# Six small embedding tables held on chip and looked up by one-hot matmul, with set-up buffers sharing space with h1 and h2

A Trainium2 kernel in raw Bass, reviewed for correctness before it was run.

## The reference

~~~python
import numpy as np
import jax
import jax.numpy as jnp
def _softmax(x, axis=-1):
    return jax.nn.softmax(x, axis=axis)
def _gelu(x):
    return jax.nn.gelu(x, approximate=True)
def _silu(x):
    return jax.nn.silu(x)
def _sigmoid(x):
    return jax.nn.sigmoid(x)
def _layernorm(x, axis=-1, eps=1e-05):
    m = jnp.mean(x, axis=axis, keepdims=True)
    v = jnp.var(x, axis=axis, keepdims=True)
    return (x - m) / jnp.sqrt(v + eps)
def _scatter_add(tgt, idx, src, axis=0):
    return tgt.at[idx].add(src)
def _segment_sum(src, seg, n):
    return jax.ops.segment_sum(src, seg, n)
kernel_name = 'mk_dlrm_tower_d1_rec_r8_0c508f'
def setup_inputs(seed: int=0):
    np.random.seed(seed)
    _w = jnp.asarray
    def _rec_inputs():
        import jax
        import jax.numpy as jnp
        _tk = jax.random.key(seed)
        ids = jnp.stack([jax.random.randint(jax.random.fold_in(_tk, 200 + f), (2048,), 0, v, jnp.int32) for f, v in enumerate([12500, 12500, 1250, 1000, 125000, 1000, 1000, 1000, 1250, 1250, 12500, 12500, 12500, 1250, 12500, 1250, 1250, 1000, 1000, 1250, 1250, 1000, 12500, 1000, 12500, 1250])], axis=1)
        tbl_0 = 0.05 * jax.random.normal(jax.random.fold_in(_tk, 500 + 0), (12500, 128), jnp.float32)
        tbl_1 = 0.05 * jax.random.normal(jax.random.fold_in(_tk, 500 + 1), (12500, 128), jnp.float32)
        tbl_2 = 0.05 * jax.random.normal(jax.random.fold_in(_tk, 500 + 2), (1250, 128), jnp.float32)
        tbl_3 = 0.05 * jax.random.normal(jax.random.fold_in(_tk, 500 + 3), (1000, 128), jnp.float32)
        tbl_4 = 0.05 * jax.random.normal(jax.random.fold_in(_tk, 500 + 4), (125000, 128), jnp.float32)
        tbl_5 = 0.05 * jax.random.normal(jax.random.fold_in(_tk, 500 + 5), (1000, 128), jnp.float32)
        tbl_6 = 0.05 * jax.random.normal(jax.random.fold_in(_tk, 500 + 6), (1000, 128), jnp.float32)
        tbl_7 = 0.05 * jax.random.normal(jax.random.fold_in(_tk, 500 + 7), (1000, 128), jnp.float32)
        tbl_8 = 0.05 * jax.random.normal(jax.random.fold_in(_tk, 500 + 8), (1250, 128), jnp.float32)
        tbl_9 = 0.05 * jax.random.normal(jax.random.fold_in(_tk, 500 + 9), (1250, 128), jnp.float32)
        tbl_10 = 0.05 * jax.random.normal(jax.random.fold_in(_tk, 500 + 10), (12500, 128), jnp.float32)
        tbl_11 = 0.05 * jax.random.normal(jax.random.fold_in(_tk, 500 + 11), (12500, 128), jnp.float32)
        tbl_12 = 0.05 * jax.random.normal(jax.random.fold_in(_tk, 500 + 12), (12500, 128), jnp.float32)
        tbl_13 = 0.05 * jax.random.normal(jax.random.fold_in(_tk, 500 + 13), (1250, 128), jnp.float32)
        tbl_14 = 0.05 * jax.random.normal(jax.random.fold_in(_tk, 500 + 14), (12500, 128), jnp.float32)
        tbl_15 = 0.05 * jax.random.normal(jax.random.fold_in(_tk, 500 + 15), (1250, 128), jnp.float32)
        tbl_16 = 0.05 * jax.random.normal(jax.random.fold_in(_tk, 500 + 16), (1250, 128), jnp.float32)
        tbl_17 = 0.05 * jax.random.normal(jax.random.fold_in(_tk, 500 + 17), (1000, 128), jnp.float32)
        tbl_18 = 0.05 * jax.random.normal(jax.random.fold_in(_tk, 500 + 18), (1000, 128), jnp.float32)
        tbl_19 = 0.05 * jax.random.normal(jax.random.fold_in(_tk, 500 + 19), (1250, 128), jnp.float32)
        tbl_20 = 0.05 * jax.random.normal(jax.random.fold_in(_tk, 500 + 20), (1250, 128), jnp.float32)
        tbl_21 = 0.05 * jax.random.normal(jax.random.fold_in(_tk, 500 + 21), (1000, 128), jnp.float32)
        tbl_22 = 0.05 * jax.random.normal(jax.random.fold_in(_tk, 500 + 22), (12500, 128), jnp.float32)
        tbl_23 = 0.05 * jax.random.normal(jax.random.fold_in(_tk, 500 + 23), (1000, 128), jnp.float32)
        tbl_24 = 0.05 * jax.random.normal(jax.random.fold_in(_tk, 500 + 24), (12500, 128), jnp.float32)
        tbl_25 = 0.05 * jax.random.normal(jax.random.fold_in(_tk, 500 + 25), (1250, 128), jnp.float32)
        _rk = jax.random.fold_in(_tk, 7)
        r_dense_features = -0.000520686 + 1.00062 * jax.random.normal(jax.random.fold_in(_rk, 101), (2048, 128), jnp.float32)
        W_top1 = 0.0405887 * jax.random.normal(jax.random.fold_in(_tk, 801), (607, 512), jnp.float32)
        W_top2 = 0.0441942 * jax.random.normal(jax.random.fold_in(_tk, 802), (512, 256), jnp.float32)
        W_top3 = 0.0625 * jax.random.normal(jax.random.fold_in(_tk, 803), (256, 1), jnp.float32)
        b_top1 = jnp.zeros((512,), jnp.float32)
        b_top2 = jnp.zeros((256,), jnp.float32)
        return (r_dense_features, ids, tbl_0, tbl_1, tbl_2, tbl_3, tbl_4, tbl_5, tbl_6, tbl_7, tbl_8, tbl_9, tbl_10, tbl_11, tbl_12, tbl_13, tbl_14, tbl_15, tbl_16, tbl_17, tbl_18, tbl_19, tbl_20, tbl_21, tbl_22, tbl_23, tbl_24, tbl_25, W_top1, b_top1, W_top2, b_top2, W_top3)
    r_dense_features, ids, tbl_0, tbl_1, tbl_2, tbl_3, tbl_4, tbl_5, tbl_6, tbl_7, tbl_8, tbl_9, tbl_10, tbl_11, tbl_12, tbl_13, tbl_14, tbl_15, tbl_16, tbl_17, tbl_18, tbl_19, tbl_20, tbl_21, tbl_22, tbl_23, tbl_24, tbl_25, W_top1, b_top1, W_top2, b_top2, W_top3 = _rec_inputs()
    def _L0_rec_setup():
        import jax, jax.numpy as jnp
        import numpy as np
        F = 26
        N = F + 1
        _TRIU_I, _TRIU_J = np.triu_indices(N, k=1)
        key = jax.random.key(seed)
        k1, k2 = jax.random.split(key)
        B, D = (2048, 128)
        dense_features = jax.random.normal(k1, (B, D), dtype=jnp.float32)
        sparse_features = jax.random.normal(k2, (B, F, D), dtype=jnp.float32)
        return {'dense_features': dense_features, 'sparse_features': sparse_features}
    _L0_rec_all = _L0_rec_setup()
    _L0_rec_in = {k: v for k, v in _L0_rec_all.items() if k in ()}
    del _L0_rec_all
    return {'r_dense_features': r_dense_features, 'ids': ids, 'tbl_0': tbl_0, 'tbl_1': tbl_1, 'tbl_2': tbl_2, 'tbl_3': tbl_3, 'tbl_4': tbl_4, 'tbl_5': tbl_5, 'tbl_6': tbl_6, 'tbl_7': tbl_7, 'tbl_8': tbl_8, 'tbl_9': tbl_9, 'tbl_10': tbl_10, 'tbl_11': tbl_11, 'tbl_12': tbl_12, 'tbl_13': tbl_13, 'tbl_14': tbl_14, 'tbl_15': tbl_15, 'tbl_16': tbl_16, 'tbl_17': tbl_17, 'tbl_18': tbl_18, 'tbl_19': tbl_19, 'tbl_20': tbl_20, 'tbl_21': tbl_21, 'tbl_22': tbl_22, 'tbl_23': tbl_23, 'tbl_24': tbl_24, 'tbl_25': tbl_25, 'W_top1': W_top1, 'b_top1': b_top1, 'W_top2': W_top2, 'b_top2': b_top2, 'W_top3': W_top3}
def reference(r_dense_features, ids, tbl_0, tbl_1, tbl_2, tbl_3, tbl_4, tbl_5, tbl_6, tbl_7, tbl_8, tbl_9, tbl_10, tbl_11, tbl_12, tbl_13, tbl_14, tbl_15, tbl_16, tbl_17, tbl_18, tbl_19, tbl_20, tbl_21, tbl_22, tbl_23, tbl_24, tbl_25, W_top1, b_top1, W_top2, b_top2, W_top3):
    import jax
    import jax.numpy as jnp
    def _L0_rec_ref(dense_features, sparse_features):
        import jax, jax.numpy as jnp
        import numpy as np
        F = 26
        N = F + 1
        _TRIU_I, _TRIU_J = np.triu_indices(N, k=1)
        combined = jnp.concatenate([dense_features[:, None, :], sparse_features], axis=1)
        interactions = jnp.einsum('bnd,bmd->bnm', combined, combined)
        interactions_flat = interactions[:, _TRIU_I, _TRIU_J]
        return jnp.concatenate([dense_features, interactions_flat], axis=1)
    e = jnp.stack([tbl_0[ids[:, 0]], tbl_1[ids[:, 1]], tbl_2[ids[:, 2]], tbl_3[ids[:, 3]], tbl_4[ids[:, 4]], tbl_5[ids[:, 5]], tbl_6[ids[:, 6]], tbl_7[ids[:, 7]], tbl_8[ids[:, 8]], tbl_9[ids[:, 9]], tbl_10[ids[:, 10]], tbl_11[ids[:, 11]], tbl_12[ids[:, 12]], tbl_13[ids[:, 13]], tbl_14[ids[:, 14]], tbl_15[ids[:, 15]], tbl_16[ids[:, 16]], tbl_17[ids[:, 17]], tbl_18[ids[:, 18]], tbl_19[ids[:, 19]], tbl_20[ids[:, 20]], tbl_21[ids[:, 21]], tbl_22[ids[:, 22]], tbl_23[ids[:, 23]], tbl_24[ids[:, 24]], tbl_25[ids[:, 25]]], axis=1)
    z = _L0_rec_ref(r_dense_features, e)
    z = z.reshape(z.shape[0], -1)
    h = jnp.concatenate([z, r_dense_features], axis=1)
    h = jnp.maximum(h @ W_top1 + b_top1, 0.0)
    h = jnp.maximum(h @ W_top2 + b_top2, 0.0)
    y = h @ W_top3
    return y
_drawn_inputs = setup_inputs
def setup_inputs(seed=0):
    import zlib
    import numpy as np
    out = dict(_drawn_inputs(seed))
    spreads = {'b_top1': (0.0, 0.1), 'b_top2': (0.0, 0.1)}
    factors = {}
    for name, (base, spread) in spreads.items():
        noise = np.random.default_rng([zlib.crc32(name.encode()), seed]).standard_normal(out[name].shape)
        drawn = base * np.exp(spread * noise) if base else spread * noise
        out[name] = jnp.asarray(drawn.astype(out[name].dtype))
    for name, factor in factors.items():
        out[name] = (out[name] * factor).astype(out[name].dtype)
    return out
~~~

## The kernel before

This version passed the check below.

~~~python
from contextlib import ExitStack
import concourse.bass as bass
from concourse import mybir
def dlrm_tower(nc, dense, ids, tables, w_top1, b_top1, w_top2, b_top2, w_top3, out):
    fp32, i32 = mybir.dt.float32, mybir.dt.int32
    ALU, ACT = mybir.AluOpType, mybir.ActivationFunctionType
    P = 128
    B, D = dense.shape
    F = len(tables)
    N = F + 1
    H1, H2 = w_top2.shape
    PAIRS = N * (N - 1) // 2
    SLOTS = 32
    QUAD = P // SLOTS
    TILES = 4
    SUPER = TILES * P
    STEPS = B // SUPER
    GROUPS = SUPER // QUAD
    G_TILE = P // QUAD
    BANK = 512
    TB = BANK // P
    BATCHES = [range(n, min(n + TB, N)) for n in range(0, N, TB)]
    NB = len(BATCHES)
    GB = BANK // (QUAD * N)
    NG = G_TILE // GB
    ROWS = [range(j, min(j + TB, N - 1)) for j in range(0, N - 1, TB)]
    CH = 3
    PC = PAIRS // CH
    O1, O2 = H1 // P, H2 // P
    TURN, GRAM, FLIP, MLP = range(4)
    PER_STEP = [TILES * NB, TILES * NG, len(ROWS) + CH, O1 + O2 + 1]
    def pair_at(j):
        return j * (N - 1) - j * (j - 1) // 2
    def share(ring, n, engine):
        return (n + 1 - engine) // 2
    ctx = ExitStack()
    with ctx:
        def sb(name, shape, dt=fp32):
            return ctx.enter_context(nc.sbuf_tensor(name, shape, dt))
        def sem(name):
            return ctx.enter_context(nc.semaphore(name))
        emb = [sb(f"emb{t}", [P, N, D]) for t in range(TILES)]
        idx = [sb(f"idx{t}", [P, F], i32) for t in range(TILES)]
        feats = [sb(f"feats{i}", [P, P, SLOTS]) for i in range(2)]
        denseT = sb("denseT", [P, QUAD, GROUPS])
        gram = sb("gram", [P, GROUPS, N])
        pairs = sb("pairs", [P, QUAD, PAIRS])
        pairsT = sb("pairsT", [P, CH, SUPER])
        h1 = sb("h1", [P, O1, SUPER])
        h2 = sb("h2", [P, O2, SUPER])
        y = sb("y", [P, STEPS, QUAD])
        w1_dense = sb("w1_dense", [P, H1])
        w1_again = sb("w1_again", [P, H1])
        w1_pairs = sb("w1_pairs", [P, CH, H1])
        w2 = sb("w2", [P, O1, H2])
        w3 = sb("w3", [P, O2])
        b1 = sb("b1", [P, O1])
        b2 = sb("b2", [P, O2])
        ident = sb("ident", [P, P])
        bank = [[ctx.enter_context(nc.psum_tensor(f"{name}{i}", [P, BANK], fp32)) for i in range(2)]
                for name in ("ps_turn", "ps_gram", "ps_flip", "ps_mlp")]
        s_weights = sem("s_weights")
        s_blank = sem("s_blank")
        s_ident = sem("s_ident")
        s_zeroed = sem("s_zeroed")
        s_w1_dense = sem("s_w1_dense")
        s_idx = [sem(f"s_idx{t}") for t in range(TILES)]
        s_dense = [sem(f"s_dense{t}") for t in range(TILES)]
        s_rows = [[sem(f"s_rows{t}_{k}") for k in range(NB)] for t in range(TILES)]
        filled = [sem(f"filled_{name}") for name in ("turn", "gram", "flip", "mlp")]
        taken = [[sem(f"taken_{name}_{by}") for by in ("vector", "scalar")]
                 for name in ("turn", "gram", "flip", "mlp")]
        s_begun = sem("s_begun")
        s_out = sem("s_out")
        N_WEIGHTS = 7
        def wait(eng, semaphore, s, per_step, n):
            if not isinstance(s, int) or s * per_step + n > 0:
                eng.wait_ge(semaphore, s * per_step + n)
        def gathers(k):
            return 16 * sum(n > 0 for n in BATCHES[k])
        def all_steps(eng, step):
            step(0)
            with eng.Fori(1, STEPS) as s:
                step(s)
        block = ctx.enter_context(nc.Block())
        @block.sync
        def _(sp):
            def load(t, row):
                sp.dma_start(idx[t][:, :], ids[bass.ds(row, P), :]).then_inc(s_idx[t], 16)
                sp.dma_start(emb[t][:, 0, :], dense[bass.ds(row, P), :]).then_inc(s_dense[t], 16)
            for t in range(TILES):
                load(t, t * P)
            with sp.Fori(0, STEPS - 1) as s:
                for t in range(TILES):
                    sp.wait_ge(filled[TURN], s * PER_STEP[TURN] + (t + 1) * NB)
                    load(t, (s + 1) * SUPER + t * P)
            sp.wait_ge(taken[MLP][0], STEPS * share(MLP, PER_STEP[MLP], 0))
            sp.dma_start(out.rearrange("(s g q) o -> g s (q o)", s=STEPS, q=QUAD), y[:, :, :]).then_inc(s_out, 16)
            sp.wait_ge(s_out, 16)
        @block.gpsimd
        def _(pool):
            pool.memset(ident[:, :], 0.0).then_inc(s_blank, 1)
            pool.wait_ge(s_blank, 1)
            pool.affine_select(out=ident[:, :], in_=ident[:, :], compare_op=ALU.not_equal, fill=1.0,
                               base=0, pattern=[[-1, P]], channel_multiplier=1).then_inc(s_ident, 1)
            def step(s):
                for t in range(TILES):
                    pool.wait_ge(s_idx[t], 16 * (s + 1))
                    for k, batch in enumerate(BATCHES):
                        wait(pool, filled[TURN], s, PER_STEP[TURN], t * NB + k + 1 - PER_STEP[TURN])
                        pool.sem_inc(s_begun, 1)
                        for n in batch:
                            if n > 0:
                                pool.indirect_dma_start(
                                    out=emb[t][:, n, :], out_offset=None, in_=tables[n - 1][:, :],
                                    in_offset=bass.IndirectOffsetOnAxis(ap=idx[t][:, n - 1:n], axis=0),
                                ).then_inc(s_rows[t][k], 16)
            all_steps(pool, step)
        @block.tensor
        def _(pe):
            pe.wait_ge(s_ident, 1)
            def take(ring, s, i):
                wait(pe, taken[ring][i % 2], s, share(ring, PER_STEP[ring], i % 2), share(ring, i - 1, i % 2))
                return bank[ring][i % 2]
            def taken_by(ring, s, n):
                for e in range(2):
                    pe.wait_ge(taken[ring][e], s * share(ring, PER_STEP[ring], e) + share(ring, n, e))
            def turn(s, t):
                for k, batch in enumerate(BATCHES):
                    if k == 0:
                        pe.wait_ge(s_dense[t], 16 * (s + 1))
                    pe.wait_ge(s_rows[t][k], gathers(k) * (s + 1))
                    ps = take(TURN, s, t * NB + k)
                    for a, n in enumerate(batch):
                        last = pe.transpose(ps[:, a * P:(a + 1) * P], emb[t][:, n, :], ident[:, :])
                    last.then_inc(filled[TURN], 1)
            def products(s, t):
                taken_by(TURN, s, (t + 1) * NB)
                for c in range(NG):
                    ps = take(GRAM, s, t * NG + c)
                    for a in range(GB):
                        x = feats[t % 2][:, QUAD * (c * GB + a):QUAD * (c * GB + a + 1), :]
                        last = pe.matmul(ps[:, a * QUAD * N:(a + 1) * QUAD * N], x, x[:, :, 0:N],
                                         start=True, stop=True)
                    last.then_inc(filled[GRAM], 1)
            def step(s):
                for t in range(TILES):
                    turn(s, t)
                    products(s, t)
                taken_by(GRAM, s, PER_STEP[GRAM])
                for r, rows in enumerate(ROWS):
                    ps = take(FLIP, s, r)
                    for a, j in enumerate(rows):
                        last = pe.transpose(ps[:, a * P:(a + 1) * P], gram[:, :, j], ident[:, :])
                    last.then_inc(filled[FLIP], 1)
                taken_by(FLIP, s, len(ROWS))
                for c in range(CH):
                    ps = take(FLIP, s, len(ROWS) + c)
                    for q in range(QUAD):
                        last = pe.transpose(ps[0:PC, q * P:(q + 1) * P], pairs[:, q, c * PC:(c + 1) * PC],
                                            ident[:, :])
                    last.then_inc(filled[FLIP], 1)
                taken_by(FLIP, s, PER_STEP[FLIP])
                for o in range(O1):
                    if isinstance(s, int) and o == 0:
                        pe.wait_ge(s_weights, 16 * N_WEIGHTS)
                        pe.wait_ge(s_w1_dense, 1)
                    if not isinstance(s, int) and o < 2:
                        pe.wait_ge(taken[MLP][1 - o], s * share(MLP, PER_STEP[MLP], 1 - o))
                        pe.wait_ge(taken[MLP][o], s * share(MLP, PER_STEP[MLP], o))
                    ps = bank[MLP][o % 2] if o < 2 else take(MLP, s, o)
                    pe.matmul(ps[:, :], w1_dense[:, o * P:(o + 1) * P], denseT[:, :, :], start=True, stop=False)
                    for c in range(CH):
                        last = pe.matmul(ps[:, :], w1_pairs[0:PC, c, o * P:(o + 1) * P], pairsT[0:PC, c, :],
                                         start=False, stop=c == CH - 1)
                    last.then_inc(filled[MLP], 1)
                taken_by(MLP, s, O1)
                for o in range(O2):
                    ps = take(MLP, s, O1 + o)
                    for c in range(O1):
                        last = pe.matmul(ps[:, :], w2[:, c, o * P:(o + 1) * P], h1[:, c, :],
                                         start=c == 0, stop=c == O1 - 1)
                    last.then_inc(filled[MLP], 1)
                taken_by(MLP, s, O1 + O2)
                ps = take(MLP, s, O1 + O2)
                for q in range(QUAD):
                    for c in range(O2):
                        last = pe.matmul(ps[:, q:q + 1], h2[:, c, q * P:(q + 1) * P], w3[:, c:c + 1],
                                         start=c == 0, stop=c == O2 - 1)
                last.then_inc(filled[MLP], 1)
            all_steps(pe, step)
        def take_out(eng, me, copy, relu_bias, s):
            def mine(ring, first, count):
                for i in range(first, first + count):
                    if i % 2 == me:
                        wait(eng, filled[ring], s, PER_STEP[ring], i + 1)
                        yield i, i - first, bank[ring][me]
            for t in range(TILES):
                wait(eng, filled[GRAM], s, PER_STEP[GRAM], (t - 1) * NG)
                if t == 0:
                    wait(eng, filled[MLP], s, PER_STEP[MLP], O1 - PER_STEP[MLP])
                    wait(eng, filled[FLIP], s, PER_STEP[FLIP], len(ROWS) - PER_STEP[FLIP])
                for i, k, ps in mine(TURN, t * NB, NB):
                    n0, n1 = BATCHES[k][0], BATCHES[k][-1] + 1
                    if k == 0:
                        copy(denseT[:, :, t * G_TILE:(t + 1) * G_TILE],
                             ps[:, 0:P].rearrange("p (g q) -> p q g", q=QUAD))
                    copy(feats[t % 2][:, :, n0:n1],
                         ps[:, 0:(n1 - n0) * P].rearrange("p (n b) -> p b n", b=P)).then_inc(taken[TURN][me], 1)
                for i, c, ps in mine(GRAM, t * NG, NG):
                    blocks = ps[:, 0:GB * QUAD * N].rearrange("p (a q n) -> p a q n", q=QUAD, n=N)
                    g0 = t * G_TILE + c * GB
                    for q in range(QUAD):
                        last = copy(gram[SLOTS * q:SLOTS * q + N, g0:g0 + GB, :],
                                    blocks[SLOTS * q:SLOTS * q + N, :, q, :])
                    last.then_inc(taken[GRAM][me], 1)
            wait(eng, filled[FLIP], s, PER_STEP[FLIP], 0)
            for i, r, ps in mine(FLIP, 0, len(ROWS)):
                for a, j in enumerate(ROWS[r]):
                    src = ps[:, a * P:(a + 1) * P].rearrange("p (q i) -> p q i", i=SLOTS)[:, :, j + 1:N]
                    last = copy(pairs[:, :, pair_at(j):pair_at(j) + N - 1 - j], src)
                last.then_inc(taken[FLIP][me], 1)
            wait(eng, filled[MLP], s, PER_STEP[MLP], O1 - PER_STEP[MLP])
            for i, c, ps in mine(FLIP, len(ROWS), CH):
                copy(pairsT[0:PC, c, :], ps[0:PC, :]).then_inc(taken[FLIP][me], 1)
            wait(eng, filled[MLP], s, PER_STEP[MLP], 0)
            for i, o, ps in mine(MLP, 0, O1):
                relu_bias(h1[:, o, :], ps[:, :], b1[:, o:o + 1]).then_inc(taken[MLP][me], 1)
            for i, o, ps in mine(MLP, O1, O2):
                relu_bias(h2[:, o, :], ps[:, :], b2[:, o:o + 1]).then_inc(taken[MLP][me], 1)
            for i, _, ps in mine(MLP, O1 + O2, 1):
                copy(y[:, s, :] if isinstance(s, int) else y[:, bass.ds(s, 1), :],
                     ps[:, 0:QUAD]).then_inc(taken[MLP][me], 1)
        @block.vector
        def _(dve):
            for x in feats:
                dve.memset(x[:, :, N:SLOTS], 0.0).then_inc(s_zeroed, 1)
            dve.memset(gram[:, :, :], 0.0).then_inc(s_zeroed, 1)
            dve.wait_ge(s_weights, 16 * N_WEIGHTS)
            dve.tensor_tensor(w1_dense[:, :], w1_dense[:, :], w1_again[:, :], ALU.add).then_inc(s_w1_dense, 1)
            dve.wait_ge(s_zeroed, 3)
            def copy(dst, src):
                return dve.tensor_copy(dst, src)
            def relu_bias(dst, src, bias):
                return dve.tensor_scalar(dst, src, bias, 0.0, ALU.add, ALU.max)
            all_steps(dve, lambda s: take_out(dve, 0, copy, relu_bias, s))
        @block.scalar
        def _(act):
            act.dma_start(w1_dense[:, :], w_top1[0:D, :]).then_inc(s_weights, 16)
            act.dma_start(w1_again[:, :], w_top1[D + PAIRS:2 * D + PAIRS, :]).then_inc(s_weights, 16)
            act.dma_start(w1_pairs[0:PC, :, :],
                          w_top1[D:D + PAIRS, :].rearrange("(c p) n -> p c n", c=CH)).then_inc(s_weights, 16)
            act.dma_start(w2[:, :, :], w_top2.rearrange("(c p) n -> p c n", p=P)).then_inc(s_weights, 16)
            with nc.allow_non_contiguous_dma(reason="a few hundred words"):
                act.dma_start(w3[:, :], w_top3.rearrange("(c p) o -> p (c o)", p=P)).then_inc(s_weights, 16)
                act.dma_start(b1[:, :], b_top1.rearrange("(c p) -> p c", p=P)).then_inc(s_weights, 16)
                act.dma_start(b2[:, :], b_top2.rearrange("(c p) -> p c", p=P)).then_inc(s_weights, 16)
            act.wait_ge(s_zeroed, 3)
            act.wait_ge(s_weights, 16 * N_WEIGHTS)
            def copy(dst, src):
                return act.activation(dst, src, ACT.Copy)
            def relu_bias(dst, src, bias):
                return act.activation(dst, src, ACT.Relu, bias=bias)
            all_steps(act, lambda s: take_out(act, 1, copy, relu_bias, s))
def kernel(**inputs):
    import numpy as np
    import concourse.bacc as bacc
    from concourse import mybir
    from concourse.bass_utils import run_bass_kernel_spmd
    nc = bacc.Bacc("TRN2", target_bir_lowering=False, num_devices=1)
    arrays, ap = {}, {}
    for name, value in inputs.items():
        a = np.ascontiguousarray(value)
        arrays[f"in_{name}"] = a
        ap[name] = nc.dram_tensor(f"in_{name}", a.shape, mybir.dt.from_np(a.dtype), kind="ExternalInput").ap()
    batch = inputs["ids"].shape[0]
    y = nc.dram_tensor("out_y", (batch, 1), mybir.dt.float32, kind="ExternalOutput").ap()
    tables = [ap[f"tbl_{f}"] for f in range(inputs["ids"].shape[1])]
    dlrm_tower(nc, ap["r_dense_features"], ap["ids"], tables, ap["W_top1"], ap["b_top1"],
               ap["W_top2"], ap["b_top2"], ap["W_top3"], y)
    return run_bass_kernel_spmd(nc, [arrays], core_ids=[0]).results[0]["out_y"]
~~~

## The change

The change takes six 1000-row tables out of the per-row gathers. Each table is loaded once, split into three bf16 parts that together carry the fp32 value, and kept in SBUF. VectorE compares broadcast ids with row numbers to form one-hot columns, and TensorE multiplies parts by one-hots so that the transposed embedding lands in the turn ring. The staging buffers and the second copy of the dense weights borrow `h1` and `h2`, which are idle until the first MLP.

~~~diff
--- before.py
+++ after.py
@@ -1,9 +1,9 @@
 from contextlib import ExitStack
 import concourse.bass as bass
 from concourse import mybir
-def dlrm_tower(nc, dense, ids, tables, w_top1, b_top1, w_top2, b_top2, w_top3, out):
-    fp32, i32 = mybir.dt.float32, mybir.dt.int32
+def dlrm_tower(nc, dense, ids, ids_t, tables, w_top1, b_top1, w_top2, b_top2, w_top3, out):
+    fp32, bf16, i32 = mybir.dt.float32, mybir.dt.bfloat16, mybir.dt.int32
     ALU, ACT = mybir.AluOpType, mybir.ActivationFunctionType
     P = 128
     B, D = dense.shape
     F = len(tables)
@@ -17,10 +17,21 @@
     STEPS = B // SUPER
     GROUPS = SUPER // QUAD
     G_TILE = P // QUAD
     BANK = 512
+    LOCAL = 6
+    CHUNKS = 8
+    R_MAX = CHUNKS * P
+    fits = [n for n in range(1, N) if tables[n - 1].shape[0] % CHUNKS == 0 and tables[n - 1].shape[0] <= R_MAX]
+    local = sorted(sorted(fits, key=lambda n: tables[n - 1].shape[0])[:LOCAL])
+    fetched = [n for n in range(N) if n not in local]
+    RC = [tables[n - 1].shape[0] // CHUNKS for n in local]
+    PARTS = 3
     TB = BANK // P
-    BATCHES = [range(n, min(n + TB, N)) for n in range(0, N, TB)]
+    far = [fetched[a:a + TB] for a in range(0, len(fetched), TB)]
+    near = [local[a:a + (LOCAL + 1) // 2] for a in range(0, LOCAL, (LOCAL + 1) // 2)]
+    BATCHES = far[:4] + near + far[4:]
+    IS_NEAR = [b in near for b in BATCHES]
     NB = len(BATCHES)
     GB = BANK // (QUAD * N)
     NG = G_TILE // GB
     ROWS = [range(j, min(j + TB, N - 1)) for j in range(0, N - 1, TB)]
@@ -38,9 +49,13 @@
         def sb(name, shape, dt=fp32):
             return ctx.enter_context(nc.sbuf_tensor(name, shape, dt))
         def sem(name):
             return ctx.enter_context(nc.semaphore(name))
-        emb = [sb(f"emb{t}", [P, N, D]) for t in range(TILES)]
+        emb = [sb(f"emb{t}", [P, len(fetched), D]) for t in range(TILES)]
+        ids_all = [sb(f"ids_all{t}", [P, LOCAL, P], i32) for t in range(TILES)]
+        row_no = sb("row_no", [P, CHUNKS], i32)
+        is_row = sb("is_row", [P, LOCAL, CHUNKS, P], bf16)
+        parts = sb("parts", [P, LOCAL, PARTS, CHUNKS, D], bf16)
         idx = [sb(f"idx{t}", [P, F], i32) for t in range(TILES)]
         feats = [sb(f"feats{i}", [P, P, SLOTS]) for i in range(2)]
         denseT = sb("denseT", [P, QUAD, GROUPS])
         gram = sb("gram", [P, GROUPS, N])
@@ -48,10 +63,11 @@
         pairsT = sb("pairsT", [P, CH, SUPER])
         h1 = sb("h1", [P, O1, SUPER])
         h2 = sb("h2", [P, O2, SUPER])
         y = sb("y", [P, STEPS, QUAD])
+        stage = [h1[:, 2 * i:2 * i + 2, :].rearrange("p a (b d) -> p (a b) d", d=D) for i in range(2)]
+        w1_again = h2[:, 0, :]
         w1_dense = sb("w1_dense", [P, H1])
-        w1_again = sb("w1_again", [P, H1])
         w1_pairs = sb("w1_pairs", [P, CH, H1])
         w2 = sb("w2", [P, O1, H2])
         w3 = sb("w3", [P, O2])
         b1 = sb("b1", [P, O1])
@@ -69,16 +85,24 @@
         s_rows = [[sem(f"s_rows{t}_{k}") for k in range(NB)] for t in range(TILES)]
         filled = [sem(f"filled_{name}") for name in ("turn", "gram", "flip", "mlp")]
         taken = [[sem(f"taken_{name}_{by}") for by in ("vector", "scalar")]
                  for name in ("turn", "gram", "flip", "mlp")]
+        s_ids_all = [sem(f"s_ids_all{t}") for t in range(TILES)]
+        s_row_no = sem("s_row_no")
+        s_staged = [sem(f"s_staged{i}") for i in range(2)]
+        s_part = sem("s_part")
+        s_rest = sem("s_rest")
+        s_is_row = sem("s_is_row")
         s_begun = sem("s_begun")
         s_out = sem("s_out")
         N_WEIGHTS = 7
         def wait(eng, semaphore, s, per_step, n):
             if not isinstance(s, int) or s * per_step + n > 0:
                 eng.wait_ge(semaphore, s * per_step + n)
         def gathers(k):
             return 16 * sum(n > 0 for n in BATCHES[k])
+        def compared(s, t, l):
+            return s * TILES * LOCAL + t * LOCAL + l + 1
         def all_steps(eng, step):
             step(0)
             with eng.Fori(1, STEPS) as s:
                 step(s)
@@ -87,10 +111,22 @@
         def _(sp):
             def load(t, row):
                 sp.dma_start(idx[t][:, :], ids[bass.ds(row, P), :]).then_inc(s_idx[t], 16)
                 sp.dma_start(emb[t][:, 0, :], dense[bass.ds(row, P), :]).then_inc(s_dense[t], 16)
-            for t in range(TILES):
+                for l, n in enumerate(local):
+                    sp.dma_start(ids_all[t][:, l, :],
+                                 ids_t[n - 1:n, bass.ds(row, P)].to_broadcast([P, P])).then_inc(s_ids_all[t], 16)
+            def stage_table(l):
+                sp.dma_start(stage[l % 2][0:RC[l], :, :],
+                             tables[local[l] - 1].rearrange("(c p) d -> p c d", c=CHUNKS)).then_inc(s_staged[l % 2], 16)
+            load(0, 0)
+            stage_table(0)
+            stage_table(1)
+            for t in range(1, TILES):
                 load(t, t * P)
+            for l in range(2, LOCAL):
+                sp.wait_ge(s_part, PARTS * (l - 1))
+                stage_table(l)
             with sp.Fori(0, STEPS - 1) as s:
                 for t in range(TILES):
                     sp.wait_ge(filled[TURN], s * PER_STEP[TURN] + (t + 1) * NB)
                     load(t, (s + 1) * SUPER + t * P)
@@ -102,18 +138,22 @@
             pool.memset(ident[:, :], 0.0).then_inc(s_blank, 1)
             pool.wait_ge(s_blank, 1)
             pool.affine_select(out=ident[:, :], in_=ident[:, :], compare_op=ALU.not_equal, fill=1.0,
                                base=0, pattern=[[-1, P]], channel_multiplier=1).then_inc(s_ident, 1)
+            assert len(set(RC)) == 1
+            pool.iota(row_no[:, :], pattern=[[RC[0], CHUNKS]], base=0, channel_multiplier=1).then_inc(s_row_no, 1)
             def step(s):
                 for t in range(TILES):
                     pool.wait_ge(s_idx[t], 16 * (s + 1))
                     for k, batch in enumerate(BATCHES):
+                        if IS_NEAR[k]:
+                            continue
                         wait(pool, filled[TURN], s, PER_STEP[TURN], t * NB + k + 1 - PER_STEP[TURN])
                         pool.sem_inc(s_begun, 1)
                         for n in batch:
                             if n > 0:
                                 pool.indirect_dma_start(
-                                    out=emb[t][:, n, :], out_offset=None, in_=tables[n - 1][:, :],
+                                    out=emb[t][:, fetched.index(n), :], out_offset=None, in_=tables[n - 1][:, :],
                                     in_offset=bass.IndirectOffsetOnAxis(ap=idx[t][:, n - 1:n], axis=0),
                                 ).then_inc(s_rows[t][k], 16)
             all_steps(pool, step)
         @block.tensor
@@ -124,16 +164,32 @@
                 return bank[ring][i % 2]
             def taken_by(ring, s, n):
                 for e in range(2):
                     pe.wait_ge(taken[ring][e], s * share(ring, PER_STEP[ring], e) + share(ring, n, e))
+            def look_up(s, t, k):
+                ps = take(TURN, s, t * NB + k)
+                for a, n in enumerate(BATCHES[k]):
+                    l = local.index(n)
+                    if isinstance(s, int) and t == 0:
+                        pe.wait_ge(s_part, PARTS * (l + 1))
+                    pe.wait_ge(s_is_row, compared(s, t, l))
+                    for c in range(CHUNKS):
+                        for x in range(PARTS):
+                            last = pe.matmul(ps[:, a * P:(a + 1) * P], parts[0:RC[l], l, x, c, :],
+                                             is_row[0:RC[l], l, c, :], start=c == 0 and x == 0,
+                                             stop=c == CHUNKS - 1 and x == PARTS - 1)
+                last.then_inc(filled[TURN], 1)
             def turn(s, t):
                 for k, batch in enumerate(BATCHES):
+                    if IS_NEAR[k]:
+                        look_up(s, t, k)
+                        continue
                     if k == 0:
                         pe.wait_ge(s_dense[t], 16 * (s + 1))
                     pe.wait_ge(s_rows[t][k], gathers(k) * (s + 1))
                     ps = take(TURN, s, t * NB + k)
                     for a, n in enumerate(batch):
-                        last = pe.transpose(ps[:, a * P:(a + 1) * P], emb[t][:, n, :], ident[:, :])
+                        last = pe.transpose(ps[:, a * P:(a + 1) * P], emb[t][:, fetched.index(n), :], ident[:, :])
                     last.then_inc(filled[TURN], 1)
             def products(s, t):
                 taken_by(TURN, s, (t + 1) * NB)
                 for c in range(NG):
@@ -188,9 +244,9 @@
                         last = pe.matmul(ps[:, q:q + 1], h2[:, c, q * P:(q + 1) * P], w3[:, c:c + 1],
                                          start=c == 0, stop=c == O2 - 1)
                 last.then_inc(filled[MLP], 1)
             all_steps(pe, step)
-        def take_out(eng, me, copy, relu_bias, s):
+        def take_out(eng, me, copy, relu_bias, s, between=None):
             def mine(ring, first, count):
                 for i in range(first, first + count):
                     if i % 2 == me:
                         wait(eng, filled[ring], s, PER_STEP[ring], i + 1)
@@ -200,14 +256,19 @@
                 if t == 0:
                     wait(eng, filled[MLP], s, PER_STEP[MLP], O1 - PER_STEP[MLP])
                     wait(eng, filled[FLIP], s, PER_STEP[FLIP], len(ROWS) - PER_STEP[FLIP])
                 for i, k, ps in mine(TURN, t * NB, NB):
-                    n0, n1 = BATCHES[k][0], BATCHES[k][-1] + 1
+                    batch = BATCHES[k]
                     if k == 0:
                         copy(denseT[:, :, t * G_TILE:(t + 1) * G_TILE],
                              ps[:, 0:P].rearrange("p (g q) -> p q g", q=QUAD))
-                    copy(feats[t % 2][:, :, n0:n1],
-                         ps[:, 0:(n1 - n0) * P].rearrange("p (n b) -> p b n", b=P)).then_inc(taken[TURN][me], 1)
+                    cuts = [a for a in range(len(batch)) if a == 0 or batch[a] != batch[a - 1] + 1] + [len(batch)]
+                    for a0, a1 in zip(cuts, cuts[1:]):
+                        last = copy(feats[t % 2][:, :, batch[a0]:batch[a0] + a1 - a0],
+                                    ps[:, a0 * P:a1 * P].rearrange("p (n b) -> p b n", b=P))
+                    last.then_inc(taken[TURN][me], 1)
+                    if between:
+                        between(s, t, k)
                 for i, c, ps in mine(GRAM, t * NG, NG):
                     blocks = ps[:, 0:GB * QUAD * N].rearrange("p (a q n) -> p a q n", q=QUAD, n=N)
                     g0 = t * G_TILE + c * GB
                     for q in range(QUAD):
@@ -236,27 +297,53 @@
             for x in feats:
                 dve.memset(x[:, :, N:SLOTS], 0.0).then_inc(s_zeroed, 1)
             dve.memset(gram[:, :, :], 0.0).then_inc(s_zeroed, 1)
             dve.wait_ge(s_weights, 16 * N_WEIGHTS)
-            dve.tensor_tensor(w1_dense[:, :], w1_dense[:, :], w1_again[:, :], ALU.add).then_inc(s_w1_dense, 1)
+            dve.tensor_tensor(w1_dense[:, :], w1_dense[:, :], w1_again, ALU.add).then_inc(s_w1_dense, 1)
+            for l in range(LOCAL):
+                for x in range(PARTS - 1):
+                    dve.wait_ge(s_part, PARTS * l + x + 1)
+                    rest = stage[l % 2][0:RC[l], :, :]
+                    dve.tensor_tensor(rest, rest, parts[0:RC[l], l, x, :, :], ALU.subtract).then_inc(s_rest, 1)
             dve.wait_ge(s_zeroed, 3)
             def copy(dst, src):
                 return dve.tensor_copy(dst, src)
             def relu_bias(dst, src, bias):
                 return dve.tensor_scalar(dst, src, bias, 0.0, ALU.add, ALU.max)
-            all_steps(dve, lambda s: take_out(dve, 0, copy, relu_bias, s))
+            def compare(s, t, k):
+                if k not in (0, 2):
+                    return
+                if k == 0:
+                    dve.wait_ge(s_ids_all[t], 16 * LOCAL * (s + 1))
+                    if isinstance(s, int) and t == 0:
+                        dve.wait_ge(s_row_no, 1)
+                    wait(dve, filled[TURN], s, PER_STEP[TURN], (t - 1) * NB + 6)
+                half = (LOCAL + 1) // 2
+                for l in range(0, half) if k == 0 else range(half, LOCAL):
+                    dve.tensor_tensor(is_row[:, l, :, :], ids_all[t][:, l:l + 1, :].to_broadcast([P, CHUNKS, P]),
+                                      row_no[:, :].rearrange("p (c o) -> p c o", o=1).to_broadcast([P, CHUNKS, P]),
+                                      ALU.is_equal).then_inc(s_is_row, 1)
+            all_steps(dve, lambda s: take_out(dve, 0, copy, relu_bias, s, compare))
         @block.scalar
         def _(act):
             act.dma_start(w1_dense[:, :], w_top1[0:D, :]).then_inc(s_weights, 16)
-            act.dma_start(w1_again[:, :], w_top1[D + PAIRS:2 * D + PAIRS, :]).then_inc(s_weights, 16)
+            act.dma_start(w1_again, w_top1[D + PAIRS:2 * D + PAIRS, :]).then_inc(s_weights, 16)
             act.dma_start(w1_pairs[0:PC, :, :],
                           w_top1[D:D + PAIRS, :].rearrange("(c p) n -> p c n", c=CH)).then_inc(s_weights, 16)
             act.dma_start(w2[:, :, :], w_top2.rearrange("(c p) n -> p c n", p=P)).then_inc(s_weights, 16)
             with nc.allow_non_contiguous_dma(reason="a few hundred words"):
                 act.dma_start(w3[:, :], w_top3.rearrange("(c p) o -> p (c o)", p=P)).then_inc(s_weights, 16)
                 act.dma_start(b1[:, :], b_top1.rearrange("(c p) -> p c", p=P)).then_inc(s_weights, 16)
                 act.dma_start(b2[:, :], b_top2.rearrange("(c p) -> p c", p=P)).then_inc(s_weights, 16)
+            for l in range(LOCAL):
+                act.wait_ge(s_staged[l % 2], 16 * (l // 2 + 1))
+                for x in range(PARTS):
+                    if x > 0:
+                        act.wait_ge(s_rest, (PARTS - 1) * l + x)
+                    act.activation(parts[0:RC[l], l, x, :, :], stage[l % 2][0:RC[l], :, :],
+                                   ACT.Copy).then_inc(s_part, 1)
             act.wait_ge(s_zeroed, 3)
+            act.wait_ge(s_w1_dense, 1)
             act.wait_ge(s_weights, 16 * N_WEIGHTS)
             def copy(dst, src):
                 return act.activation(dst, src, ACT.Copy)
             def relu_bias(dst, src, bias):
@@ -272,10 +359,12 @@
     for name, value in inputs.items():
         a = np.ascontiguousarray(value)
         arrays[f"in_{name}"] = a
         ap[name] = nc.dram_tensor(f"in_{name}", a.shape, mybir.dt.from_np(a.dtype), kind="ExternalInput").ap()
+    arrays["in_ids_t"] = np.ascontiguousarray(np.asarray(inputs["ids"]).T)
+    ids_t = nc.dram_tensor("in_ids_t", arrays["in_ids_t"].shape, mybir.dt.int32, kind="ExternalInput").ap()
     batch = inputs["ids"].shape[0]
     y = nc.dram_tensor("out_y", (batch, 1), mybir.dt.float32, kind="ExternalOutput").ap()
     tables = [ap[f"tbl_{f}"] for f in range(inputs["ids"].shape[1])]
-    dlrm_tower(nc, ap["r_dense_features"], ap["ids"], tables, ap["W_top1"], ap["b_top1"],
+    dlrm_tower(nc, ap["r_dense_features"], ap["ids"], ids_t, tables, ap["W_top1"], ap["b_top1"],
                ap["W_top2"], ap["b_top2"], ap["W_top3"], y)
     return run_bass_kernel_spmd(nc, [arrays], core_ids=[0]).results[0]["out_y"]
~~~

## The check

The check is the build for the chip, then a run in the instruction-level simulator with its race detector on. The run must end, and the outputs must be finite and agree with the reference within bounds. The ways it can end:

A. it passes
B. a data race: two accesses to the same memory (SBUF, PSUM or DRAM) that nothing orders, a PSUM bank conflict among them
C. a semaphore race: a wait that different increments can meet, or an increment or clear that is not ordered with a wait and can change what the wait sees
D. deadlock or hang: instructions wait on each other for ever, whether the build finds the cycle, the simulator stops, or the run times out
E. NaN or inf turns up in an output or on the way
F. wrong values: finite, but they differ from the reference by more than the check allows
G. a read of memory that was never written or still holds another tile's data, or an access out of bounds
H. the build refuses the kernel: no space, an operand or instruction that the hardware rules do not allow, or a check of the builder such as low-precision accumulation
I. the chip stops the program with an error

## The review, before the run

**Shapes.** The fits are n = 4, 6, 7, 8, 18, 19, 22, 24, so `local` = [4, 6, 7, 8, 18, 19], `fetched` has 21 entries and every RC is 125. BATCHES is [0–3], [5,9,10,11], [12–15], [16,17,20,21], [4,6,7], [8,18,19], [22–25], [26]. NB is 8, PER_STEP[TURN] is 32, and all 27 columns of `feats` are covered. The `cuts` split non-consecutive batches correctly, for example 5 | 9–11.

**Space.** SBUF comes to about 190,500 bytes per partition, under the roughly 208 KiB usable. PSUM is still eight banks, and about 70 semaphores are used.

**Layout.** Table row c·125+p goes to partition p, chunk c. The iota gives 125c+p. Partitions 125–127 of `row_no` would alias the next chunk, but the matmul slices `0:RC[l]`. `parts.T @ is_row` is [d, batch], the same orientation as the transposes.

**Staging in h1 (least trusted).**
- ACT waits `s_staged[l % 2]` at 16·(l//2+1). SP restages l only after `s_part` ≥ 3(l−1), which is all three parts of table l−2.
- Part x>0 waits `s_rest` ≥ 2l+x, and VectorE waits `s_part` ≥ 3l+x+1. The two alternate strictly, so each in-place subtract is ordered against both ACT reads.
- The first `relu_bias` into `h1` follows filled[MLP]. PE reaches that only after waiting `s_part` ≥ 18 in `look_up`, so every staging read is finished. ACT's own writes also follow `s_rest` ≥ 12.

**w1_again in h2.** VectorE reads it before `s_w1_dense`. PE waits for that before the MLP, and ACT now waits for it too.

**is_row, a single buffer.**
- Filling is counted by `compared` = 24s+6t+l+1, and VectorE increments in that same order.
- Reuse waits filled[TURN] ≥ 32s+8(t−1)+6. The near batches are k=4 and k=5, so count 6 means both are done. At t=0 of a later step this is 32(s−1)+30, which is tile 3, k=5.

**ids_all.** Six DMAs give 96 per step, and the wait is `16 * LOCAL * (s + 1)`. SP reloads after filled[TURN] ≥ 32s+8(t+1). PE gets there only after all six `s_is_row` waits, so both the reads and the earlier semaphore wait come first.

**Parity.** NB is now 8, so k=0 and k=2 always belong to VectorE. `compare` therefore runs exactly twice per tile. With the old odd NB of 7 this would have failed on odd tiles.

**Deadlock.**
- `look_up` at k=4 needs l=0..2, compared after VectorE takes k=0. At k=5 it needs l=3..5, compared after k=2. VectorE waits on nothing later than filled 3 for these, so there is no cycle.
- In the prologue SP issues every tile's loads before its first `s_part` wait. The ACT, VectorE and SP handshake starts from DMAs that wait on nothing.

**Gathers.** Pool skips near batches, and PE never waits on their `s_rows`. `gathers(k)` is 48 at k=0, 64 for full batches and 16 for [26]. `emb` is indexed by `fetched.index(n)` on both sides, and dense stays at slot 0. PE sees every gather before SP reloads `idx`.

**PSUM.** Groups within a bank run one after another, each from `start` to `stop`. A later start clears bits and not data, as the Trainium skill's PSUM page states. Copies read only columns filled in that turn. `take` keeps writer and reader apart.

**Numerics.** Ids are below 1000, so fp32 compares are exact. Three bf16 parts hold an fp32 mantissa, the residual subtractions are exact, and 0/1 products accumulate in fp32. Unwritten partitions of `parts` are never read.

**Build.** The tensor_tensor with fp32 and bf16 inputs, int32 compares with bf16 output, and the broadcast row DMA with a dynamic offset are among the new forms. None breaks a stated rule. Both VectorE inputs start at partition 0, and the last dimension of every new DMA is contiguous.

Chances: A 83%, B 4%, C 2%, D 2%, E 1%, F 2%, G 1%, H 4%, I 1%.
Forecast: A.

## The result

The version passed the check.

## Why

Every new sharing of memory is ordered by a chain of waits, and the counts agree on every trip. The pass agrees with this reading. No run with a wait or a part left out is shown, so the broken variants below are all marked not run.

**Staging inside `h1`.** ACT and VectorE alternate on each table. VectorE waits with `dve.wait_ge(s_part, PARTS * l + x + 1)`, and ACT waits with `act.wait_ge(s_rest, (PARTS - 1) * l + x)`. The third part of a table therefore completes only after both subtractions. `sp.wait_ge(s_part, PARTS * (l - 1))` then lets table l overwrite the half that table l−2 used: 3 for l=2, 12 for l=5. A wait lower by one would let the DMA land while the residual for the third part is still being formed or read, which is a race (not run).

**`h1` handed to the MLP.** The last look-up of tile 0 waits `s_part` ≥ 18, and PE reaches the first MLP matmul later. ACT and VectorE write `h1` only after `filled[MLP]`, so staging is over. ACT has also passed `s_rest` ≥ 12, the last subtraction.

**`w1_again` in `h2`.** VectorE reads it before it increments `s_w1_dense`, and PE waits for that count. `h2[:, 0, :]` is later written by ring index 4, which belongs to VectorE itself.

**One `is_row` for all tiles.** PE reads it only after `pe.wait_ge(s_is_row, compared(s, t, l))`, which is 24s+6t+l+1 and matches the order of the increments. Rewriting starts after VectorE has seen `filled[TURN]` ≥ 32s+8t+1, because `mine` waits for `i + 1` at k=0. That already exceeds the explicit wait of 32s+8(t−1)+6, so the explicit wait adds no ordering. Comparing tile t+1 before VectorE has waited for tile t's k=6 would have made that wait necessary.

**Parity.** Six far batches and two near ones give NB = 8. Index t·8+k then has the parity of k on every tile, so VectorE always sees k=0 and k=2 and `compare` always runs twice. With NB = 7, as before the change, tile 1 would give k=0 and k=2 to ScalarE. `compare` would not run there, and PE would wait on `s_is_row` for ever (not run).

**`ids_all`.** Six DMAs add 96 per load, and VectorE waits for the full 96(s+1). SP reloads after tile t's eight fills, which PE finishes only after all six compares of that tile.

**Partitions 125 to 127.** There `row_no` equals row numbers of the next chunk (for the last chunk, numbers past the table), and `parts` was never written. The slices `0:RC[l]` on both matmul operands keep these partitions out. Full-height operands would have read unwritten memory (not run).

**Values.** Ids under 1000 compare exactly in fp32. The three bf16 parts carry the fp32 mantissa, and every other product in the sum is zero. Each PSUM group runs from start to stop before the next group in its bank, so a later start destroys no open sum.

**Not settled.** The bounds of the check are not shown, so whether two parts would also have passed is unknown. Nothing shown gives the speed of either version. By the byte counts, separate staging and `w1_again` buffers would bring SBUF to about 200,700 bytes, still under 208 KiB; whether the builder would accept that is not run.

## On a chip

The ordering rests on semaphore waits in the code. Between the two in-place subtractions of a table there is a wait through ACT, which matters because the Trainium skill's VectorE page reports stale same-engine reads without one. The exact rounding of ScalarE's copy from fp32 to bf16 and the speed on a chip are shown by nothing here.

## The review in hindsight

The forecast was right. The deciding step was to count each shared buffer to the end: `s_part` to 18 before `h1` is written, `s_is_row` as 24s+6t+l+1, and 96 per step for `ids_all`. The parity paragraph was the sharpest, since it found that `compare` depends on NB being even, which no assertion states.

Two places were thinner than they could be. The review gave the explicit `filled[TURN]` wait as the guard of `is_row`, although the wait in `mine` at k=0 already covers it. The deadlock paragraph also left out the entry waits of `take_out` on GRAM, MLP and FLIP. They are harmless, because PE fills those rings earlier in its own order, but that line of the argument was missing.

## What to carry to other kernels

When set-up data borrows a buffer that the main loop writes later, follow a chain of waits from the last set-up access of each engine and DMA to the first loop write, for every engine that writes it. When work hangs on particular ring indices and engines share the ring by parity, check that the batches per tile keep that parity on every tile. When a table fills fewer than 128 partitions, check that both matmul operands are cut to the filled rows, since an index pattern may match beyond them.
